# A change to a kernel

A Trainium2 kernel in raw Bass. Each change is traced through the code before it is run; then its result is given, and at the end why.

## The inputs

From the reference program:

~~~python
kernel_name = 'mk_xattn_ffn_d1_seqx_r4_c09d8c'
~~~

The reference program's inputs, by name, type and shape:

~~~text
x: float32 [8, 100, 256]
ctx_1024: float32 [8, 361, 256]
L0_ffn_ln1_g: float32 [256]
L0_ffn_ln1_b: float32 [256]
L0_ffn_attn_w: float32 [256, 256]
L0_ffn_ln2_g: float32 [256]
L0_ffn_ln2_b: float32 [256]
L0_ffn_gate_w: float32 [8, 256]
L0_ffn_gate_proj: float32 [8, 1024, 256]
L0_ffn_up_proj: float32 [8, 1024, 256]
L0_ffn_down_proj: float32 [8, 256, 1024]
~~~

## The kernel

This version passes the check below. Parts that the changes do not touch are left out, as marked.

~~~python
from contextlib import ExitStack
import concourse.bass as bass
from concourse import mybir
F32 = mybir.dt.float32
BF16 = mybir.dt.bfloat16
U32 = mybir.dt.uint32
I32 = mybir.dt.int32
ALU = mybir.AluOpType
ACT = mybir.ActivationFunctionType
AX_X = mybir.AxisListType.X
NB = 8
J = 100
NI = 361
H = 256
HC = H // 128
F = 1024
FC = F // 128
NE = 8
BR = 25
KB = 16
NK = -(-NI // BR)
CB = 4
CR = CB * BR
NC = -(-NI // CR)
ROWS = [min(CR, NI - c * CR) for c in range(NC)]
BLOCKS = [min(CB, NK - c * CB) for c in range(NC)]
# ... lines 27 to 32 stand in the diff
TOP = 2
# ... lines 34 to 41 stand in the diff
        def sb(name, shape, dt=F32):
            return stack.enter_context(nc.sbuf_tensor(name, shape, dt))
        def sem(name):
            return stack.enter_context(nc.semaphore(name))
# ... lines 46 to 52 stand in the diff
        shared = sb("shared", [128, W * (BR + 1) * 2])
        trail = sb("trail", [128, W, 2 * BR + 1], BF16)
        stage = sb("stage", [128, NC, NB, J])
        ctxn = sb("ctxn", [128, NC, NB, H])
        xs = sb("xs", [128, NB, H])
        xn = sb("xn", [128, NB, H])
        xT = sb("xT", [128, HC, NB, J])
        attn_w = sb("attn_w", [128, HC, H])
        gate_w = sb("gate_w", [128, HC, NE])
        ln_w = sb("ln_w", [128, 4, HC])
        ident = sb("ident", [128, 128])
# ... lines 64 to 73 stand in the diff
        step_in = sb("step_in", [128, 2, 2 * BR], BF16)
        top = sb("top", [128, NB, 8])
        logit = sb("logit", [128, NB, NE])
        topi = sb("topi", [128, NB, 8], U32)
        topf = sb("topf", [128, NB, 2])
        tops = sb("tops", [128, NB, 2])
# ... lines 80 to 82 left out
        before = sb("before", [128, ST], BF16)
# ... lines 84 to 89 left out
        ends = sb("ends", [128, NE])
        base = sb("base", [128, NE])
        place = sb("place", [128, NB, NE])
# ... lines 93 to 98 stand in the diff
        wrap = sb("wrap", [128, 2, NT])
# ... lines 100 to 107 stand in the diff
        row_in = flat[:, 2048:2560].rearrange("p (q h) -> p q h", q=2)
        flat = big[:, :, :].rearrange("p r w -> p (r w)")
# ... lines 110 to 116 stand in the diff
        xsq = cost[:, :, :].rearrange("p s r -> p (s r)")[:, BR + 1:BR + 1 + HC * NB * J].rearrange(
            "p (c b j) -> p c b j", c=HC, b=NB)
        bb = xn[0:CR, :, :].rearrange("p b h -> p (b h)")[:, 0:NB * J].rearrange("p (h n) -> p h n", h=2)
        half = shared[:, :].bitcast(BF16)
        NA = W * (BR + 1) * 2
# ... lines 122 to 130 stand in the diff
        s_cn = [sem(f"ctx_n_loaded{c}") for c in range(NC)]
        s_small = sem("small_loaded")
        s_w = [sem(f"expert_loaded{i}") for i in range(RING)]
        s_pool = sem("constants_ready")
        s_v = sem("vector_step")
        s_var = sem("variances_ready")
        s_std = sem("std_ready")
        s_norm = sem("normed_ready")
        s_tr = sem("transposed")
        s_trc = sem("transposed_copied")
# ... lines 141 to 146 left out
        s_skew = [sem(f"distances_skewed{c}") for c in range(NC)]
        s_rows = [sem(f"distance_rows_stored{c}") for c in range(NC)]
        s_prow = [sem(f"path_rows_stored{c}") for c in range(NC)]
        s_back = sem("path_steps")
        s_path = sem("path_copied")
# ... lines 152 to 162 stand in the diff
        s_sig = sem("gate_weights")
        s_gu = sem("gate_up_ready")
        s_silu = sem("silu_ready")
        s_hid = sem("hidden_ready")
        s_ht = sem("hidden_turned")
# ... lines 168 to 191 stand in the diff
        def _(sp):
            sp.dma_start(xs[0:J, :, :], x).then_inc(s_x, 16)
            for c in range(NC):
                n, o = ROWS[c], HC * NB * c * CR
                sp.dma_start(shared[:, o:o + HC * NB * n], ctx_t[:, o:o + HC * NB * n]).then_inc(s_ct[c], 16)
                sp.dma_start(ctxn[0:n, c, :, :], ctx_n[c * CR:c * CR + n, :, :]).then_inc(s_cn[c], 16)
            sp.dma_start(attn_w[:, :, :], attn_t).then_inc(s_small, 16)
            sp.dma_start(gate_w[:, :, :], gate_t).then_inc(s_small, 16)
            sp.dma_start(ln_w[:, :, :], ln).then_inc(s_small, 16)
            sp.wait_ge(s_pool, POOL_EARLY)
            for c in range(NC):
                sp.wait_ge(s_rows[c], 16)
# ... lines 204 to 207 left out
            def load_expert(e):
                r = weights[:, e % RING, :]
                n = HC * F
                sp.dma_start(r[:, 0:n], gate_proj[e]).then_inc(s_w[e % RING], 16)
                sp.dma_start(r[:, n:2 * n], up_proj[e]).then_inc(s_w[e % RING], 16)
# ... lines 213 to 236 stand in the diff
                sp.wait_ge(s_down, last_tile * 2 + 1)
                load_expert(e)
                sp.wait_ge(s_w[e % RING], 48 * (e // RING + 1))
                sp.sem_inc(s_ready, 1)
        @block.gpsimd
        def _(pool):
            pool.memset(ident[:, :], 0.0).then_inc(s_pool, 1)
            pool.memset(eps[:, :], EPS).then_inc(s_pool, 1)
            pool.wait_ge(s_pool, 2)
            pool.affine_select(out=ident[:, :], in_=ident[:, :], compare_op=ALU.not_equal, fill=1.0,
                               base=0, pattern=[[-1, 128]], channel_multiplier=1).then_inc(s_pool, 1)
            pool.memset(quarter[:, :], 0.25).then_inc(s_pool, 1)
            pool.memset(stage[:, NC - 1, :, :], 0.0).then_inc(s_pool, 1)
            pool.memset(big[:, :, :], BIG).then_inc(s_pool, 1)
            pool.memset(cost[:, 0, :], BIG).then_inc(s_pool, 1)
            pool.iota(iota_e[:, :], pattern=[[1, NE]], base=0, channel_multiplier=0,
                      allow_small_or_imprecise_dtypes=True).then_inc(s_pool, 1)
            pool.iota(steps[:, :], pattern=[[ST, MT]], base=0, channel_multiplier=0,
                      allow_small_or_imprecise_dtypes=True).then_inc(s_pool, 1)
            pool.iota(tile_no[:, :], pattern=[[1, NT]], base=0, channel_multiplier=0,
                      allow_small_or_imprecise_dtypes=True).then_inc(s_pool, 1)
# ... lines 258 to 300 stand in the diff
                    nc.scalar.activation(xT[:, c, G * h:G * h + G, :],
                                         bank[2 * c + h][:, 0:G * J].rearrange("p (b j) -> p b j", b=G),
                                         ACT.Copy, scale=-2.0).then_inc(s_trc, 1)
            def row_norms(c):
                act.wait_ge(s_cn[c], 16)
                for b in range(NB):
                    if c + b:
                        act.wait_ge(s_aa, c * NB + b)
                    nc.scalar.activation(sq[0:ROWS[c], :], ctxn[0:ROWS[c], c, b, :], ACT.Square,
                                         accum_out=aa[0:ROWS[c], c, b:b + 1]).then_inc(s_aa, 1)
            row_norms(0)
            for c in range(NC):
                if c + 1 < NC:
                    row_norms(c + 1)
                for h in range(2):
                    act.wait_ge(s_sqd, 2 * c + h + 1)
                    v = stage[0:ROWS[c], c, G * h:G * h + G, :]
                    nc.scalar.activation(v, v, ACT.Sqrt).then_inc(s_dist, 1)
                act.wait_ge(s_dist, 2 * c + 2)
                if c == NC - 1:
                    act.wait_ge(s_pool, POOL_EARLY)
                nr = BLOCKS[c] * BR
                act.dma_start(rows_out[c * CR:c * CR + nr, :, :], stage[0:nr, c, :, :]).then_inc(s_rows[c], 16)
            for s0, s1 in COPIES:
                act.wait_ge(s_back, W - s0)
# ... lines 326 to 352 stand in the diff
                act.wait_ge(s_gu, n + 1)
                if not isinstance(n, int) or n >= 2:
                    act.wait_ge(s_hid, n - 1)
                nc.scalar.activation(act_g[:, q, :], bank[q][:, :], ACT.Silu).then_inc(s_silu, 1)
            def copy_hidden(n, q):
                act.wait_ge(s_ht, n + 1)
                if not isinstance(n, int) or n >= 2:
# ... lines 360 to 378 stand in the diff
                tile(2 * i + 1, 1)
                tile(2 * i + 2, 0)
            silu(2 * NT - 1, 1)
# ... lines 382 to 384 left out
        def _(dve):
            done = [0]
            def link(ins):
# ... lines 388 to 408 stand in the diff
                    dve.wait_ge(s_trc, HC * h + c + 1)
                    v = xT[:, c, G * h:G * h + G, :]
                    nc.vector.tensor_tensor(xsq[:, c, G * h:G * h + G, :], v, v, ALU.mult).then_inc(s_xsq, 1)
            dve.wait_ge(s_pool, POOL_EARLY)
# ... lines 413 to 427 left out
            dve.wait_ge(s_pool, POOL_EARLY)
# ... lines 429 to 434 left out
            for s in range(W):
                if s % CB == 0 and s // CB < NC:
                    dve.wait_ge(s_skew[s // CB], 16 * BLOCKS[s // CB])
                nc.vector.stream_shuffle(cost[:, s + 1, 0:1], cost[:, s, BR:BR + 1],
                                         [(p & 16) | ((p - 1) & 15) for p in range(32)]).then_inc(s_v, 1)
                nc.vector.tensor_tensor(best[:, s % 2, :], cost[:, s, 0:BR], cost[:, s, 1:BR + 1], ALU.min).then_inc(s_v, 1)
# ... lines 441 to 444 left out
            dve.wait_ge(s_pool, POOL_ALL)
# ... lines 446 to 461 left out
            for s in reversed(range(W)):
                if s < W - 1:
                    nc.vector.stream_shuffle(trail[:, s, 0:1], trail[:, s + 1, 2 * BR:2 * BR + 1], down).then_inc(s_v, 1)
                    t = trail[:, s + 1, 0:2]
                    pair = bass.AP(tensor=t.tensor, offset=t.offset, ap=[list(t.ap[0]), [2, BR], [2, 2]])
                    nc.vector.tensor_tensor(step0.rearrange("p (r t) -> p r t", t=2), pair,
                                            goes[:, s + 1, 0:BR, :], ALU.mult).then_inc(s_v, 1)
                    done[0] += 2
                    dve.wait_ge(s_v, done[0])
                nc.vector.tensor_tensor_scan(trail[:, s, 1:2 * BR + 1],
# ... lines 472 to 510 stand in the diff
            link(last)
            for b in range(NB):
                nc.vector.max_index(out=topi[0:J, b, :], in_max=top[0:J, b, :], in_values=logit[0:J, b, :])
            nc.vector.tensor_tensor(tops[0:J, :, 0], top[0:J, :, 0], top[0:J, :, 1], ALU.subtract)
            nc.vector.tensor_tensor(tops[0:J, :, 1], top[0:J, :, 1], top[0:J, :, 0], ALU.subtract).then_inc(s_dif, 1)
            dve.wait_ge(s_dif, 1)
            link(nc.vector.tensor_copy(topf[0:J, :, :], topi[0:J, :, 0:2]))
            for k in range(TOP):
                last = nc.vector.tensor_tensor(picked[0:J, k, :, :], iota_e[0:J, :].unsqueeze(1).to_broadcast([J, NB, NE]),
                                               topf[0:J, :, k:k + 1].to_broadcast([J, NB, NE]), ALU.is_equal)
# ... lines 521 to 530 stand in the diff
                                         steps[:, :].unsqueeze(1).to_broadcast([128, NE, MT]), ALU.is_gt))
            link(nc.vector.tensor_reduce(tiles[:, :], more[:, :, :], AX_X, ALU.add))
            link(nc.vector.tensor_tensor_scan(ends[:, :], tiles[:, :], zero8[:, :], 0.0, ALU.add, ALU.add))
            link(nc.vector.tensor_tensor(base[:, :], ends[:, :], tiles[:, :], ALU.subtract))
            link(nc.vector.tensor_scalar(base[:, :], base[:, :], float(ST), None, ALU.mult))
            link(nc.vector.tensor_tensor(place[0:J, :, :], bank[7][0:J, 0:NB * NE].rearrange("p (b e) -> p b e", b=NB),
                                         base[0:J, :].unsqueeze(1).to_broadcast([J, NB, NE]), ALU.add))
            for k in range(TOP):
# ... lines 539 to 545 stand in the diff
            link(nc.vector.tensor_scalar(tile_e[:, :], tile_e[:, :], float(NE - 1), None, ALU.min))
            nc.vector.tensor_scalar(wrap[:, 0, :], tile_e[:, :], float(RING), -float(RING), ALU.is_ge, ALU.mult)
            link(nc.vector.tensor_scalar(wrap[:, 1, :], tile_e[:, :], float(2 * RING), -float(RING), ALU.is_ge, ALU.mult))
            link(nc.vector.tensor_tensor(wrap[:, 0, :], wrap[:, 0, :], wrap[:, 1, :], ALU.add))
            link(nc.vector.tensor_tensor(tile_w[:, :], wrap[:, 0, :], tile_e[:, :], ALU.add))
# ... lines 551 to 556 stand in the diff
                    dve.wait_ge(s_gu, 2 * t - 2)
                for c in range(HC):
# ... lines 559 to 561 left out
            def hidden(n, q):
# ... lines 563 to 565 left out
                nc.vector.tensor_tensor(hid[:, q, :], act_g[:, q, :], bank[2 + q][:, :], ALU.mult).then_inc(s_hid, 1)
            def scale(t, p):
# ... lines 568 to 574 stand in the diff
            hidden(0, 0)
# ... lines 576 to 585 stand in the diff
                scale(t - 1, 1 - p)
                hidden(2 * t + 2, 0)
# ... lines 588 to 596 left out
        def _(pe):
            pe.wait_ge(s_pool, POOL_FIRST)
            for h in range(2):
                for c in range(HC):
# ... lines 601 to 604 left out
                    last.then_inc(s_tr, 1)
            for n in range(2 * NC):
# ... lines 607 to 609 left out
                pe.wait_ge(s_trc, HC * h + HC)
# ... lines 611 to 618 left out
                if c == 0:
                    pe.wait_ge(s_xsq, HC * h + HC)
                    for kc in range(HC):
                        last = nc.tensor.matmul(bank[h][0:CR, 0:G * J], quarter[:, :],
                                                xsq[:, kc, G * h:G * h + G, :].rearrange("p b j -> p (b j)"),
                                                start=(kc == 0), stop=(kc == HC - 1))
                    last.then_inc(s_bb, 1)
# ... lines 626 to 663 stand in the diff
            for d in range(1, NB):
                nc.tensor.matmul(bank[7][0:J, d * NE:NB * NE], ones[0:J, 0:J], chosen_f[:, 0:(NB - d) * NE],
                                 start=False, stop=(d == NB - 1))
            for b in range(NB):
# ... lines 668 to 681 stand in the diff
                    last = nc.tensor.transpose(bank[7][:, c * ST:(c + 1) * ST],
                                               row_in[:, p, c * 128:(c + 1) * 128],
                                               ident[:, :])
                last.then_inc(s_in_t, 1)
# ... lines 686 to 707 left out
            def down(n, q, t, p, at):
# ... lines 709 to 711 left out
                for f in range(4):
                    o = 2 * HC * F + (4 * q + f) * H
# ... lines 714 to 724 stand in the diff
                if not isinstance(t, int) or t < NT - 1:
# ... lines 726 to 738 stand in the diff
    import numpy as np
    import concourse.bacc as bacc
# ... lines 741 to 761 left out
        args.append(nc.dram_tensor(name, a.shape, mybir.dt.from_np(a.dtype), kind="ExternalInput").ap())
    args.append(nc.dram_tensor("out", (NB * J + ST, H), F32, kind="ExternalOutput").ap())
    align_and_route(nc, *args)
    got = run_bass_kernel_spmd(nc, [arrays], core_ids=[0]).results[0]["out"]
    return np.ascontiguousarray(got[0:NB * J].reshape(NB, J, H))
~~~

## The check

Each version is built for the chip and then run in the instruction-level simulator with its race detector on. The run must end, and the outputs must be finite and agree with the reference within bounds. A version can fail by a data race, a semaphore race, a deadlock, NaN or inf, wrong values, a read of memory that it has not written, or a refusal by the build. The simulator fills memory that was never written with NaN and refuses most reads of bytes that still belong to an earlier tile. The race detector takes semaphore waits and drains, with what follows from them, as order. Queue order serves between TensorE's matmuls and transposes, except in the row-tile case below; on another engine it does not order a compute instruction's write after an earlier compute instruction's read, whatever the distance. It also counts as data races, when nothing orders them, two engines on one PSUM bank and 32-partition quadrant, reads included; two matmuls from different row tiles of one tiling mode into one bank and quadrant; and two Pool instructions in which different Q7 cores both read or both write the same 16 partitions, the cores being counted from each operand's start partition. A wait on an engine's compute instruction covers its earlier compute instructions. Most reads of SBUF or PSUM bytes last written under another tensor's name are refused, padding included.

## Change 1, to the kernel above

~~~diff
--- before.py
+++ after.py
@@ -27,6 +27,8 @@
 W = J + NK - 1
 END_K, END_R = (NI - 1) // BR, (NI - 1) % BR
 G = 4
+PG = NB // 2
+LAG = [0, 1, 2, 3, 4]
 BIG = 1e30
 EPS = 1e-5
 RING = 3
@@ -34,8 +36,6 @@
 ST = 128
 NT = (TOP * NB * J + NE * (ST - 1)) // ST
 MT = -(-NB * J // ST)
-ROW = H + 4
-ID, W2, WD, E1 = H, H + 1, H + 2, H + 3
 EW = 3 * HC * F
 def align_and_route(nc, x, ctx_t, ctx_n, ln, attn_t, gate_t, gate_proj, up_proj, down_proj, out):
     with ExitStack() as stack:
@@ -46,7 +46,7 @@
         bank = [stack.enter_context(nc.psum_tensor(f"bank{i}", [128, 512], F32)) for i in range(8)]
         rows_out = nc.dram_tensor("distance_rows", (NK * BR, NB, J), F32, kind="Internal").ap()
         rows_back = nc.dram_tensor("path_rows", (NK * BR, NB, J), F32, kind="Internal").ap()
-        routed = nc.dram_tensor("routed_rows", (NT * ST, ROW), F32, kind="Internal").ap()
+        normed = nc.dram_tensor("normed_rows", (NB * J, H), F32, kind="Internal").ap()
         weights = sb("weights", [128, RING, EW])
         big = sb("big", [128, BR, W])
         cost = sb("cost", [128, W + 1, BR + 1])
@@ -64,10 +64,11 @@
         quarter = sb("quarter", [128, CR])
         seed = sb("seed", [128, 2 * BR], BF16)
         first = sb("first", [128, 2])
-        bn6 = sb("bn6", [128, NB, 6])
-        mv = sb("mv", [128, NB, 2])
-        std = sb("std", [128, NB])
-        rstd = sb("rstd", [128, NB])
+        bn6 = sb("bn6", [128, 3, NB, 6])
+        mv = sb("mv", [128, 3, NB, 2])
+        std = sb("std", [128, 3, NB])
+        rstd = sb("rstd", [128, 3, NB])
+        shift = sb("shift", [128, 3, NB])
         aa = sb("aa", [128, NC, NB])
         eps = sb("eps", [128, 1])
         best = sb("best", [128, 2, BR])
@@ -93,6 +94,8 @@
         hit = sb("hit", [128, TOP, NB, NE])
         placef = sb("placef", [128, TOP, NB])
         slot = sb("slot", [128, TOP, NB], U32)
+        inner = sb("inner", [128, TOP, NB])
+        outer = sb("outer", [128, TOP, NB])
         tile_no = sb("tile_no", [128, NT])
         passed = sb("passed", [128, NT, NE])
         tile_e = sb("tile_e", [128, NT])
@@ -100,8 +103,15 @@
         tile_w = sb("tile_w", [128, NT])
         table = sb("table", [1, 2, NT], I32)
         ends_i = sb("ends_i", [1, NE], I32)
-        blank = sb("blank", [128, ROW])
+        row_no = sb("row_no", [128, ST])
+        tile_first = sb("tile_first", [128, NT])
+        token_1 = sb("token_1", [128, TOP, NB])
+        behind = sb("behind", [128, 1])
         slot_w = sb("slot_w", [128, NT])
+        slot_t = sb("slot_t", [128, NT])
+        empty = sb("empty", [128, NT])
+        fetch = sb("fetch", [128, NT], U32)
+        target = sb("target", [128, NT], U32)
         flat = cost[:, :, :].rearrange("p s r -> p (s r)")
         act_g = flat[:, 0:1024].rearrange("p (q f) -> p q f", q=2)
         hid = flat[:, 1024:2048].rearrange("p (q f) -> p q f", q=2)
@@ -110,7 +120,6 @@
         hidT = flat[:, 0:1024].rearrange("p (q f s) -> p q f s", q=2, f=4)
         tT = flat[:, 1024:1536].rearrange("p (q c s) -> p q c s", q=2, c=HC)
         scaled = flat[:, 1536:2048].rearrange("p (q h) -> p q h", q=2)
-        token = sb("token", [128, 2], U32)
         ctxT = [shared[:, HC * NB * c * CR:HC * NB * (c * CR + ROWS[c])].rearrange("p (k b r) -> p k b r", k=HC, b=NB)
                 for c in range(NC)]
         sq = cost[:, :, :].rearrange("p s r -> p (s r)")[:, 2048:2048 + H]
@@ -122,9 +131,12 @@
         ups = half[:, 0:NA].rearrange("p (s r t) -> p s r t", s=W, t=2)
         goes = half[:, NA:2 * NA].rearrange("p (s r t) -> p s r t", s=W, t=2)
         spare = ctxn[:, :, :, :].rearrange("p c b h -> p (c b h)")
-        zs = spare[:, 0:NB * ROW].rearrange("p (b h) -> p b h", b=NB)
-        hs = spare[:, NB * ROW:NB * (ROW + H)].rearrange("p (b h) -> p b h", b=NB)
-        rows = shared[:, 0:NT * ROW].rearrange("p (t h) -> p t h", t=NT)
+        zs = spare[:, 0:NB * H].rearrange("p (b h) -> p b h", b=NB)
+        hs = spare[:, NB * H:2 * NB * H].rearrange("p (b h) -> p b h", b=NB)
+        n = TOP * NB
+        match = shared[:, 0:n * ST].rearrange("p (n s) -> p n s", n=n)
+        in_tile = shared[:, n * (ST + 2 * NT):n * (ST + 3 * NT)].rearrange("p (n t) -> p n t", n=n)
+        marks = shared[:, n * ST:n * (ST + 2 * NT)].rearrange("p (n k t) -> p n k t", n=n, k=2)
         wflat = weights[:, :, :].rearrange("p r n -> p (r n)")
         s_x = sem("x_loaded")
         s_ct = [sem(f"ctx_t_loaded{c}") for c in range(NC)]
@@ -152,11 +164,18 @@
         s_unskew = [sem(f"path_staged{c}") for c in range(NC)]
         s_exp = sem("expanded")
         s_x2 = sem("residual_added")
+        s_mv = [sem(f"variances{n}") for n in range(3)]
+        s_dev = [sem(f"deviations{n}") for n in range(3)]
+        s_scale = [None, sem("scales1"), sem("scales2")]
         s_y = sem("second_norm")
         s_z = sem("third_norm")
+        s_zt = sem("third_norm_turned")
+        s_ztc = sem("third_norm_copied")
         s_att = sem("attn_ready")
         s_h = sem("h_ready")
         s_t = sem("t_ready")
+        s_tt = sem("t_turned")
+        s_ttc = sem("t_copied")
         s_log = sem("logits_ready")
         s_sum = sem("x_plus_h_ready")
         s_dif = sem("gate_difference")
@@ -168,24 +187,23 @@
         s_htc = sem("hidden_copied")
         s_down = sem("down_ready")
         s_o = sem("tile_scaled")
-        s_rin = sem("tile_rows_copied")
         s_in = sem("tile_inputs_ready")
         s_in_t = sem("tile_inputs_turned")
         s_ready = sem("experts_ready")
-        s_blank = sem("routed_rows_cleared")
         s_rank = sem("ranks_ready")
         s_pick = sem("choices_for_ranks")
-        s_slot = sem("slots_ready")
+        s_match = sem("slots_matched")
+        s_marks = sem("slots_filled")
+        s_index = sem("slot_tokens_ready")
+        s_saved = sem("normed_rows_stored")
         s_table = sem("tables_ready")
-        s_scat = sem("rows_routed")
-        s_load = [sem(f"routed_rows_loaded{i}") for i in range(NT // 4)]
-        s_tiles = sem("tiles_on_chip")
+        s_row = [sem(f"tile_rows_loaded{p}") for p in range(2)]
         s_init = sem("output_started")
         s_added = sem("tile_added")
         block = stack.enter_context(nc.Block())
         POOL_FIRST = 4
         POOL_EARLY = 7
-        POOL_ALL = POOL_EARLY + 12
+        POOL_ALL = POOL_EARLY + 15
         COPIES = [(76, W), (44, 76), (12, 44), (8, 12), (4, 8), (0, 4)]
         D_BANK = [4, 5, 6, 7, 2, 3]
         @block.sync
@@ -213,24 +231,25 @@
                 sp.dma_start(r[:, 2 * n:3 * n], down_proj[e]).then_inc(s_w[e % RING], 16)
             for e in range(RING):
                 load_expert(e)
+            def stage_path(c):
+                sp.wait_ge(s_prow[c], 16 * BLOCKS[c])
+                nr = BLOCKS[c] * BR
+                sp.dma_start(stage[0:nr, c, :, :], rows_back[c * CR:c * CR + nr, :, :]).then_inc(s_unskew[c], 16)
             for n, c in enumerate(reversed(range(NC))):
                 sp.wait_ge(s_path, len(COPIES) - NC + 1 + n)
                 for k in range(c * CB, c * CB + BLOCKS[c]):
                     sp.dma_start(rows_back[k * BR:(k + 1) * BR, :, :].rearrange("r b j -> b r j"),
                                  big[k:128:KB, :, k:k + J]).then_inc(s_prow[c], 16)
+                if c < NC - 1:
+                    stage_path(c + 1)
+            stage_path(0)
             for e in range(RING):
                 sp.wait_ge(s_w[e], 48)
                 sp.sem_inc(s_ready, 1)
-            sp.wait_ge(s_sum, 1)
+            sp.wait_ge(s_t, PG)
+            sp.dma_start(normed.rearrange("(b j) h -> j b h", b=NB), zs[0:J, :, :]).then_inc(s_saved, 16)
+            sp.wait_ge(s_sum, PG)
             sp.dma_start(out[0:NB * J, :].rearrange("(b j) h -> j b h", b=NB), xs[0:J, :, :]).then_inc(s_init, 16)
-            sp.wait_ge(s_scat, 16 * TOP * NB)
-            for i in range(NT // 4):
-                sp.dma_start(rows[:, 4 * i:4 * i + 4, :],
-                             routed[4 * i * ST:4 * (i + 1) * ST, :].rearrange("(t p) h -> p t h", p=ST)
-                             ).then_inc(s_load[i], 16)
-            for i in range(NT // 4):
-                sp.wait_ge(s_load[i], 16)
-                sp.sem_inc(s_tiles, 4)
             sp.wait_ge(s_table, 1)
             for e in range(RING, NE):
                 last_tile = sp.value_load(ends_i[0:1, e - RING:e - RING + 1], min_val=0, max_val=NT)
@@ -258,43 +277,51 @@
             pool.memset(zero8[:, :], 0.0).then_inc(s_pool, 1)
             pool.memset(ones[:, :], 1.0).then_inc(s_pool, 1)
             pool.memset(before[:, :], 1.0).then_inc(s_pool, 1)
-            pool.memset(blank[:, :], 0.0).then_inc(s_pool, 1)
-            pool.wait_ge(s_pool, POOL_EARLY + 7)
+            pool.iota(row_no[:, :], pattern=[[1, ST]], base=0, channel_multiplier=0,
+                      allow_small_or_imprecise_dtypes=True).then_inc(s_pool, 1)
+            pool.iota(tile_first[:, :], pattern=[[ST, NT]], base=0, channel_multiplier=0,
+                      allow_small_or_imprecise_dtypes=True).then_inc(s_pool, 1)
+            for k in range(TOP):
+                pool.iota(token_1[:, k, :], pattern=[[J, NB]], base=1, channel_multiplier=1,
+                          allow_small_or_imprecise_dtypes=True).then_inc(s_pool, 1)
+            pool.iota(behind[:, :], pattern=[[0, 1]], base=NB * J + 1, channel_multiplier=1,
+                      allow_small_or_imprecise_dtypes=True).then_inc(s_pool, 1)
+            pool.wait_ge(s_pool, POOL_EARLY + 11)
             pool.affine_select(out=before[:, :], in_=before[:, :], compare_op=ALU.is_gt, fill=0.0,
                                base=0, pattern=[[1, ST]], channel_multiplier=-1).then_inc(s_pool, 1)
-            pool.iota(blank[:, ID:ID + 1], pattern=[[0, 1]], base=NB * J, channel_multiplier=1,
-                      allow_small_or_imprecise_dtypes=True).then_inc(s_pool, 1)
-            pool.wait_ge(s_pool, POOL_EARLY + 9)
-            for t in range(NT):
-                pool.dma_start(routed[t * ST:(t + 1) * ST, :], blank[:, :]).then_inc(s_blank, 16)
             pool.wait_ge(s_dot, 2 * NC)
             pool.memset(ups[:, :, :, 1], 1.0).then_inc(s_pool, 1)
             pool.memset(ups[:, W - 1, 0, 0:1], 0.0).then_inc(s_pool, 1)
             pool.memset(goes[:, W - 1, 0, 0:1], 0.0).then_inc(s_pool, 1)
-            pool.wait_ge(s_exp, NB)
-            pool.iota(zs[:, :, ID], pattern=[[J, NB]], base=0, channel_multiplier=1,
-                      allow_small_or_imprecise_dtypes=True).then_inc(s_pool, 1)
-            pool.wait_ge(s_pool, POOL_ALL + 1)
-            pool.wait_ge(s_blank, 16 * NT)
-            pool.wait_ge(s_slot, 1)
-            for b in range(NB):
-                for k in range(TOP):
-                    pool.indirect_dma_start(routed[:, :], bass.IndirectOffsetOnAxis(ap=slot[0:J, k, b:b + 1], axis=0),
-                                            zs[0:J, b, :], None).then_inc(s_scat, 16)
+            for g in range(PG):
+                pool.wait_ge(s_h, g + 1)
+                pool.tensor_tensor(xs[0:J, 2 * g:2 * g + 2, :], xs[0:J, 2 * g:2 * g + 2, :],
+                                   hs[0:J, 2 * g:2 * g + 2, :], ALU.add).then_inc(s_sum, 1)
+            def fetch_rows(t):
+                if t >= 2:
+                    pool.wait_ge(s_in_t, t - 1)
+                pool.indirect_dma_start(row_in[:, t % 2, :], None, normed[:, :],
+                                        bass.IndirectOffsetOnAxis(ap=fetch[:, t:t + 1], axis=0)
+                                        ).then_inc(s_row[t % 2], 16)
+            pool.wait_ge(s_saved, 16)
+            pool.wait_ge(s_index, 1)
+            fetch_rows(0)
+            fetch_rows(1)
             pool.wait_ge(s_init, 16)
             for t in range(NT):
-                p = t % 2
+                if t + 2 < NT:
+                    fetch_rows(t + 2)
                 pool.wait_ge(s_o, t + 1)
                 if t:
                     pool.wait_ge(s_added, 16 * t)
-                pool.indirect_dma_start(out[:, :], bass.IndirectOffsetOnAxis(ap=token[:, p:p + 1], axis=0),
-                                        scaled[:, p, :], None, compute_op=ALU.add).then_inc(s_added, 16)
+                pool.indirect_dma_start(out[:, :], bass.IndirectOffsetOnAxis(ap=target[:, t:t + 1], axis=0),
+                                        scaled[:, t % 2, :], None, compute_op=ALU.add).then_inc(s_added, 16)
             pool.wait_ge(s_added, 16 * NT)
         @block.scalar
         def _(act):
             act.wait_ge(s_var, 1)
             act.wait_ge(s_pool, POOL_FIRST)
-            nc.scalar.activation(std[0:J, :], mv[0:J, :, 1], ACT.Sqrt, bias=eps[0:J, :]).then_inc(s_std, 1)
+            nc.scalar.activation(std[0:J, 0, :], mv[0:J, 0, :, 1], ACT.Sqrt, bias=eps[0:J, :]).then_inc(s_std, 1)
             for h in range(2):
                 for c in range(HC):
                     act.wait_ge(s_tr, HC * h + c + 1)
@@ -326,27 +353,46 @@
                 nc.scalar.activation(big[:, :, s0:s1].rearrange("p r w -> p w r"),
                                      trail[:, s0:s1, 2:2 * BR + 1:2][:, :, ::-1],
                                      ACT.Copy).then_inc(s_path, 1)
-            for c in reversed(range(NC)):
-                nr = BLOCKS[c] * BR
-                act.wait_ge(s_prow[c], 16 * BLOCKS[c])
-                act.dma_start(stage[0:nr, c, :, :], rows_back[c * CR:c * CR + nr, :, :]).then_inc(s_unskew[c], 16)
-            for n in range(3):
-                for g in range(2):
-                    act.wait_ge(s_var, 2 + 2 * n + g)
-                    nc.scalar.activation(std[0:J, G * g:G * g + G], mv[0:J, G * g:G * g + G, 1],
-                                         ACT.Sqrt, bias=eps[0:J, :]).then_inc(s_std, 1)
-                if n == 1:
-                    act.wait_ge(s_small, 48)
-                if n >= 1:
-                    for b in range(NB):
-                        act.wait_ge(s_tr, 4 + (n - 1) * NB + b + 1)
-                        if n == 2:
-                            act.wait_ge(s_att, NB)
-                        for c in range(HC):
-                            last = nc.scalar.activation(xT[:, c, b, :], bank[2 + b % 2][:, c * J:(c + 1) * J],
-                                                        ACT.Identity, scale=ln_w[:, 2 * n - 2, c:c + 1],
-                                                        bias=ln_w[:, 2 * n - 1, c:c + 1])
-                        last.then_inc(s_trc, 1)
+            def deviation(n, g):
+                act.wait_ge(s_mv[n], g + 1)
+                nc.scalar.activation(std[0:J, n, 2 * g:2 * g + 2], mv[0:J, n, 2 * g:2 * g + 2, 1],
+                                     ACT.Sqrt, bias=eps[0:J, :]).then_inc(s_dev[n], 1)
+            def norm(n, g, src, ready):
+                act.wait_ge(s_scale[n], g + 1)
+                for b in (2 * g, 2 * g + 1):
+                    last = nc.scalar.activation(zs[0:J, b, :], src[0:J, b, :], ACT.Identity,
+                                                scale=rstd[0:J, n, b:b + 1], bias=shift[0:J, n, b:b + 1])
+                last.then_inc(ready, 1)
+            def copy_turned(g, first_bank, gain, turned, copied):
+                act.wait_ge(turned, g + 1)
+                for c in range(HC):
+                    last = nc.scalar.activation(xT[:, c, 2 * g:2 * g + 2, :],
+                                                bank[first_bank + g % 2][:, 2 * c * J:2 * (c + 1) * J].rearrange(
+                                                    "p (b j) -> p b j", b=2),
+                                                ACT.Identity, scale=ln_w[:, gain, c:c + 1],
+                                                bias=ln_w[:, gain + 1, c:c + 1])
+                last.then_inc(copied, 1)
+            act.wait_ge(s_small, 48)
+            for turn in range(1, PG + 4):
+                g1, g2, g3 = turn - 1, turn - 2, turn - 4
+                if g1 < PG:
+                    deviation(0, g1)
+                if 0 <= g2 < PG:
+                    deviation(1, g2)
+                if 0 <= g3 < PG:
+                    deviation(2, g3)
+                if 0 <= g2 < PG:
+                    if g2 == 0:
+                        act.wait_ge(s_exp, PG)
+                    norm(1, g2, xn, s_z)
+                if 0 <= g3 < PG:
+                    act.wait_ge(s_zt, g3 + 1)
+                    norm(2, g3, hs, s_t)
+                if 0 <= g2 < PG:
+                    copy_turned(g2, 0, 0, s_zt, s_ztc)
+                if 0 <= g3 < PG:
+                    act.wait_ge(s_att, g3 + 1)
+                    copy_turned(g3, 2, 2, s_tt, s_ttc)
             act.wait_ge(s_dif, 1)
             nc.scalar.activation(tops[0:J, :, :], tops[0:J, :, :], ACT.Sigmoid).then_inc(s_sig, 1)
             def silu(n, q):
@@ -360,19 +406,11 @@
                     act.wait_ge(s_down, n)
                 nc.scalar.activation(hidT[:, q, :, :], bank[4 + q][:, :].rearrange("p (f j) -> p f j", f=4),
                                      ACT.Copy).then_inc(s_htc, 1)
-            def row_copy(t, p):
-                act.wait_ge(s_tiles, t + 1)
-                if not isinstance(t, int) or t >= 2:
-                    act.wait_ge(s_in_t, t - 1)
-                nc.scalar.activation(row_in[:, p, :], rows[:, bass.ds(t, 1), 0:H].rearrange("p a h -> p (a h)"),
-                                     ACT.Copy).then_inc(s_rin, 1)
             def tile(t, p):
-                row_copy(t + 1, 1 - p)
                 silu(2 * t + 1, 1)
                 copy_hidden(2 * t, 0)
                 silu(2 * t + 2, 0)
                 copy_hidden(2 * t + 1, 1)
-            row_copy(0, 0)
             silu(0, 0)
             tile(0, 0)
             with act.Fori(0, (NT - 2) // 2) as i:
@@ -388,21 +426,18 @@
                 done[0] += 1
                 ins.then_inc(s_v, 1)
                 dve.wait_ge(s_v, done[0])
-            def stats(g0, g1):
-                for b in range(g0, g1):
-                    last = nc.vector.bn_stats(out=bn6[0:J, b, :], in_=xs_of[b])
-                link(last)
-                for b in range(g0, g1):
-                    last = nc.vector.bn_aggr(out=mv[0:J, b, :], in_=bn6[0:J, b, :])
-                last.then_inc(s_var, 1)
             dve.wait_ge(s_x, 16)
-            xs_of = [xs[0:J, b, :] for b in range(NB)]
-            stats(0, NB)
+            for b in range(NB):
+                last = nc.vector.bn_stats(out=bn6[0:J, 0, b, :], in_=xs[0:J, b, :])
+            link(last)
+            for b in range(NB):
+                last = nc.vector.bn_aggr(out=mv[0:J, 0, b, :], in_=bn6[0:J, 0, b, :])
+            last.then_inc(s_var, 1)
             dve.wait_ge(s_std, 1)
             dve.wait_ge(s_var, 1)
-            link(nc.vector.reciprocal(rstd[0:J, :], std[0:J, :]))
+            link(nc.vector.reciprocal(rstd[0:J, 0, :], std[0:J, 0, :]))
             for b in range(NB):
-                nc.vector.tensor_scalar(xn[0:J, b, :], xs[0:J, b, :], mv[0:J, b, 0:1], rstd[0:J, b:b + 1],
+                nc.vector.tensor_scalar(xn[0:J, b, :], xs[0:J, b, :], mv[0:J, 0, b, 0:1], rstd[0:J, 0, b:b + 1],
                                         ALU.subtract, ALU.mult).then_inc(s_norm, 1)
             for h in range(2):
                 for c in range(HC):
@@ -472,39 +507,56 @@
                                              ups[:, s, 0:BR, :].rearrange("p r t -> p (r t)"), step0,
                                              trail[:, s, 0:1], ALU.mult, ALU.add).then_inc(s_back, 1)
                 dve.wait_ge(s_back, W - s)
-            for b in range(NB):
-                dve.wait_ge(s_exp, b + 1)
-                nc.vector.tensor_tensor(xs[0:J, b, :], xs[0:J, b, :], bank[b][0:J, 0:H], ALU.add).then_inc(s_x2, 1)
-            srcs = [xs, xn, xn]
-            for n in range(3):
-                if n == 2:
-                    for b in range(NB):
-                        dve.wait_ge(s_att, b + 1)
-                        dve.wait_ge(s_y, b + 1)
-                        nc.vector.tensor_tensor(hs[0:J, b, :], xn[0:J, b, :], bank[4 + b % 2][0:J, 0:H],
-                                                ALU.add).then_inc(s_h, 1)
-                src = [xs, xn, hs][n]
-                dst = [xn, zs, zs][n]
-                up = [s_y, s_z, s_t][n]
-                got = [s_x2, s_y, s_h][n]
-                xs_of = [src[0:J, b, :] for b in range(NB)]
-                dve.wait_ge(got, NB)
-                if n:
-                    dve.wait_ge([None, s_y, s_z][n], NB)
-                for g in range(2):
-                    stats(G * g, G * g + G)
-                    dve.wait_ge(s_std, 2 + 2 * n + g)
-                    dve.wait_ge(s_var, 2 + 2 * n + g)
-                    link(nc.vector.reciprocal(rstd[0:J, G * g:G * g + G], std[0:J, G * g:G * g + G]))
-                    for b in range(G * g, G * g + G):
-                        if n == 2:
-                            dve.wait_ge(s_tr, 4 + b + 1)
-                        nc.vector.tensor_scalar(dst[0:J, b, 0:H], src[0:J, b, :], mv[0:J, b, 0:1], rstd[0:J, b:b + 1],
-                                                ALU.subtract, ALU.mult).then_inc(up, 1)
-            for b in range(NB):
-                last = nc.vector.tensor_tensor(xs[0:J, b, :], xs[0:J, b, :], hs[0:J, b, :], ALU.add)
-            last.then_inc(s_sum, 1)
-            dve.wait_ge(s_log, NB)
+            def two(a, g):
+                return a[0:J, 2 * g:2 * g + 2, :]
+            def pair(i):
+                return bank[i][0:J, :].rearrange("p (b h) -> p b h", b=2)
+            for turn in range(PG + 4):
+                g0, g1, g2, g3, g4 = (turn - n for n in LAG)
+                if g0 < PG:
+                    dve.wait_ge(s_exp, g0 + 1)
+                    nc.vector.tensor_tensor(two(xs, g0), two(xs, g0), pair(4 + g0), ALU.add).then_inc(s_x2, 1)
+                for n, g in ((0, g1), (1, g2), (2, g4)):
+                    if 0 <= g < PG:
+                        dve.wait_ge(s_dev[n], g + 1)
+                        last = nc.vector.reciprocal(rstd[0:J, n, 2 * g:2 * g + 2], std[0:J, n, 2 * g:2 * g + 2])
+                if turn:
+                    link(last)
+                for n, g in ((1, g2), (2, g4)):
+                    if 0 <= g < PG:
+                        dve.wait_ge(s_mv[n], g + 1)
+                        nc.vector.scalar_tensor_tensor(shift[0:J, n, 2 * g:2 * g + 2], mv[0:J, n, 2 * g:2 * g + 2, 0], -1.0,
+                                                       rstd[0:J, n, 2 * g:2 * g + 2], ALU.mult, ALU.mult
+                                                       ).then_inc(s_scale[n], 1)
+                if 0 <= g1 < PG:
+                    dve.wait_ge(s_mv[0], g1 + 1)
+                    for b in (2 * g1, 2 * g1 + 1):
+                        nc.vector.tensor_scalar(xn[0:J, b, :], xs[0:J, b, :], mv[0:J, 0, b, 0:1], rstd[0:J, 0, b:b + 1],
+                                                ALU.subtract, ALU.mult).then_inc(s_y, 1)
+                if g0 < PG:
+                    dve.wait_ge(s_x2, g0 + 1)
+                    for b in (2 * g0, 2 * g0 + 1):
+                        last = nc.vector.bn_stats(out=bn6[0:J, 0, b, :], in_=xs[0:J, b, :])
+                if 0 <= g3 < PG:
+                    dve.wait_ge(s_att, g3 + 1)
+                    dve.wait_ge(s_exp, PG)
+                    nc.vector.tensor_tensor(two(hs, g3), two(xn, g3), pair(4 + g3 % 2), ALU.add).then_inc(s_h, 1)
+                if 0 <= g1 < PG:
+                    dve.wait_ge(s_y, 2 * g1 + 2)
+                    for b in (2 * g1, 2 * g1 + 1):
+                        last = nc.vector.bn_stats(out=bn6[0:J, 1, b, :], in_=xn[0:J, b, :])
+                if 0 <= g3 < PG:
+                    dve.wait_ge(s_h, g3 + 1)
+                    for b in (2 * g3, 2 * g3 + 1):
+                        last = nc.vector.bn_stats(out=bn6[0:J, 2, b, :], in_=hs[0:J, b, :])
+                if turn < PG + 3:
+                    link(last)
+                for n, g in ((0, g0), (1, g1), (2, g3)):
+                    if 0 <= g < PG:
+                        for b in (2 * g, 2 * g + 1):
+                            last = nc.vector.bn_aggr(out=mv[0:J, n, b, :], in_=bn6[0:J, n, b, :])
+                        last.then_inc(s_mv[n], 1)
+            dve.wait_ge(s_log, PG)
             link(nc.vector.tensor_copy(logit[0:J, :, :], bank[6][0:J, 0:NB * NE].rearrange("p (b e) -> p b e", b=NB)))
             for b in range(NB):
                 last = nc.vector.max(out=top[0:J, b, :], in_=logit[0:J, b, :])
@@ -521,10 +573,6 @@
             link(last)
             nc.vector.tensor_tensor(chosen[0:J, :, :], picked[0:J, 0, :, :], picked[0:J, 1, :, :],
                                     ALU.add).then_inc(s_pick, 1)
-            nc.vector.tensor_copy(zs[0:J, :, E1], topf[0:J, :, 0])
-            dve.wait_ge(s_sig, 1)
-            nc.vector.tensor_copy(zs[0:J, :, W2], tops[0:J, :, 1])
-            nc.vector.tensor_tensor(zs[0:J, :, WD], tops[0:J, :, 0], tops[0:J, :, 1], ALU.subtract)
             dve.wait_ge(s_rank, 1)
             link(nc.vector.tensor_copy(count[:, :], bank[7][:, NB * NE:NB * NE + NE]))
             link(nc.vector.tensor_tensor(more[:, :, :], count[:, :].unsqueeze(2).to_broadcast([128, NE, MT]),
@@ -539,7 +587,27 @@
                 last = nc.vector.tensor_tensor(hit[0:J, k, :, :], picked[0:J, k, :, :], place[0:J, :, :], ALU.mult)
             link(last)
             link(nc.vector.tensor_reduce(placef[0:J, :, :], hit[0:J, :, :, :], AX_X, ALU.add))
-            nc.vector.tensor_copy(slot[0:J, :, :], placef[0:J, :, :]).then_inc(s_slot, 1)
+            link(nc.vector.tensor_copy(slot[0:J, :, :], placef[0:J, :, :]))
+            link(nc.vector.tensor_scalar(slot[0:J, :, :], slot[0:J, :, :], ST - 1, None, ALU.bitwise_and))
+            link(nc.vector.tensor_copy(inner[0:J, :, :], slot[0:J, :, :]))
+            link(nc.vector.tensor_tensor(outer[0:J, :, :], placef[0:J, :, :], inner[0:J, :, :], ALU.subtract))
+            n = TOP * NB
+            outer_b = outer[0:J, :, :].rearrange("p k b -> p (k b)").unsqueeze(2).to_broadcast([J, n, NT])
+            link(nc.vector.tensor_tensor(in_tile[0:J, :, :], outer_b,
+                                         tile_first[0:J, :].unsqueeze(1).to_broadcast([J, n, NT]), ALU.is_equal))
+            nc.vector.tensor_tensor(marks[0:J, :, 0, :], in_tile[0:J, :, :],
+                                    token_1[0:J, :, :].rearrange("p k b -> p (k b)").unsqueeze(2).to_broadcast([J, n, NT]),
+                                    ALU.mult)
+            dve.wait_ge(s_sig, 1)
+            for k in range(TOP):
+                o = slice(k * NB, (k + 1) * NB)
+                nc.vector.tensor_tensor(marks[0:J, o, 1, :], in_tile[0:J, o, :],
+                                        tops[0:J, :, k:k + 1].to_broadcast([J, NB, NT]), ALU.mult)
+            for q in range(0, n, 4):
+                nc.vector.tensor_tensor(match[0:J, q:q + 4, :],
+                                        inner[0:J, :, :].rearrange("p k b -> p (k b)")[:, q:q + 4].unsqueeze(2).to_broadcast([J, 4, ST]),
+                                        row_no[0:J, :].unsqueeze(1).to_broadcast([J, 4, ST]),
+                                        ALU.is_equal).then_inc(s_match, 1)
             link(nc.vector.tensor_tensor(passed[:, :, :], ends[:, :].unsqueeze(1).to_broadcast([128, NT, NE]),
                                          tile_no[:, :].unsqueeze(2).to_broadcast([128, NT, NE]), ALU.is_le))
             link(nc.vector.tensor_reduce(tile_e[:, :], passed[:, :, :], AX_X, ALU.add))
@@ -551,6 +619,13 @@
             nc.vector.tensor_scalar(table[:, 1, :], tile_w[0:1, :], float(EW), None, ALU.mult)
             nc.vector.tensor_copy(table[:, 0, :], tile_e[0:1, :])
             nc.vector.tensor_copy(ends_i[:, :], ends[0:1, :]).then_inc(s_table, 1)
+            dve.wait_ge(s_marks, 1)
+            nc.vector.tensor_copy(slot_t[:, :], bank[0][:, 0:NT])
+            link(nc.vector.tensor_copy(slot_w[:, :], bank[0][:, NT:2 * NT]))
+            nc.vector.tensor_scalar(fetch[:, :], slot_t[:, :], 1.0, 0.0, ALU.subtract, ALU.max)
+            link(nc.vector.tensor_scalar(empty[:, :], slot_t[:, :], 0.0, behind[:, :], ALU.is_equal, ALU.mult))
+            nc.vector.scalar_tensor_tensor(target[:, :], empty[:, :], 1.0, slot_t[:, :],
+                                           ALU.subtract, ALU.add).then_inc(s_index, 1)
             def inputs(t, p):
                 dve.wait_ge(s_in_t, t + 1)
                 if not isinstance(t, int) or t >= 2:
@@ -568,7 +643,6 @@
                 dve.wait_ge(s_down, 2 * t + 3)
                 if not isinstance(t, int) or t >= 2:
                     dve.wait_ge(s_added, 16 * (t - 1))
-                nc.vector.tensor_copy(token[:, p:p + 1], rows[:, bass.ds(t, 1), ID])
                 nc.vector.tensor_scalar(scaled[:, p, :], bank[6][:, 0:H], slot_w[:, bass.ds(t, 1)], None,
                                         ALU.mult).then_inc(s_o, 1)
             inputs(0, 0)
@@ -576,10 +650,6 @@
             inputs(1, 1)
             hidden(1, 1)
             hidden(2, 0)
-            dve.wait_ge(s_tiles, NT)
-            link(nc.vector.tensor_tensor(slot_w[:, :], rows[:, :, E1], tile_e[:, :], ALU.is_equal))
-            link(nc.vector.tensor_tensor(slot_w[:, :], rows[:, :, WD], slot_w[:, :], ALU.mult))
-            link(nc.vector.tensor_tensor(slot_w[:, :], rows[:, :, W2], slot_w[:, :], ALU.add))
             def tile(t, p):
                 inputs(t + 1, 1 - p)
                 hidden(2 * t + 1, 1)
@@ -626,38 +696,46 @@
             for c in reversed(range(NC)):
                 pe.wait_ge(s_unskew[c], 16)
                 for b in range(NB):
-                    last = nc.tensor.matmul(bank[b][0:J, 0:H], stage[0:ROWS[c], c, b, :], ctxn[0:ROWS[c], c, b, :],
-                                            start=(c == NC - 1), stop=(c == 0))
-                    if c == 0:
+                    last = nc.tensor.matmul(bank[4 + b // 2][0:J, b % 2 * H:(b % 2 + 1) * H], stage[0:ROWS[c], c, b, :], ctxn[0:ROWS[c], c, b, :],
+                                            start=(c == NC - 1 and b % 2 == 0), stop=(c == 0 and b % 2 == 1))
+                    if c == 0 and b % 2:
                         last.then_inc(s_exp, 1)
-            def turn(n, src_sem):
-                for b in range(NB):
-                    pe.wait_ge(src_sem, b + 1)
-                    if b >= 2:
-                        pe.wait_ge(s_trc, 4 + n * NB + b - 1)
-                    elif n == 0:
-                        pe.wait_ge(s_x2, NB)
-                    for c in range(HC):
-                        last = nc.tensor.transpose(bank[2 + b % 2][:, c * J:(c + 1) * J],
-                                                   zs[0:J, b, c * 128:(c + 1) * 128], ident[0:J, 0:J])
-                    last.then_inc(s_tr, 1)
-            turn(0, s_z)
+            def turn_pair(g, first_bank, ready, turned, copied):
+                pe.wait_ge(ready, g + 1)
+                if g >= 2:
+                    pe.wait_ge(copied, g - 1)
+                for c in range(HC):
+                    for b in range(2):
+                        o = (2 * c + b) * J
+                        last = nc.tensor.transpose(bank[first_bank + g % 2][:, o:o + J],
+                                                   zs[0:J, 2 * g + b, c * 128:(c + 1) * 128], ident[0:J, 0:J])
+                last.then_inc(turned, 1)
             pe.wait_ge(s_small, 48)
-            for b in range(NB):
-                pe.wait_ge(s_trc, 4 + b + 1)
-                if b >= 2:
-                    pe.wait_ge(s_h, b - 1)
-                for c in range(HC):
-                    last = nc.tensor.matmul(bank[4 + b % 2][0:J, 0:H], xT[:, c, b, :], attn_w[:, c, :],
-                                            start=(c == 0), stop=(c == HC - 1))
-                last.then_inc(s_att, 1)
-            turn(1, s_t)
-            for b in range(NB):
-                pe.wait_ge(s_trc, 4 + NB + b + 1)
-                for c in range(HC):
-                    last = nc.tensor.matmul(bank[6][0:J, b * NE:(b + 1) * NE], xT[:, c, b, :], gate_w[:, c, :],
-                                            start=(c == 0), stop=(c == HC - 1))
-                last.then_inc(s_log, 1)
+            for turn in range(2, PG + 4):
+                g2, g3 = turn - 2, turn - 4
+                if g2 < PG:
+                    turn_pair(g2, 0, s_z, s_zt, s_ztc)
+                if 0 <= g3:
+                    turn_pair(g3, 2, s_t, s_tt, s_ttc)
+                if g2 < PG:
+                    pe.wait_ge(s_ztc, g2 + 1)
+                    pe.wait_ge(s_x2, min(g2 + 1, 2))
+                    if g2 >= 2:
+                        pe.wait_ge(s_h, g2 - 1)
+                    for b in range(2):
+                        for c in range(HC):
+                            last = nc.tensor.matmul(bank[4 + g2 % 2][0:J, b * H:(b + 1) * H], xT[:, c, 2 * g2 + b, :],
+                                                    attn_w[:, c, :], start=(c == 0), stop=(c == HC - 1))
+                    last.then_inc(s_att, 1)
+                if 0 <= g3:
+                    pe.wait_ge(s_ttc, g3 + 1)
+                    if g3 == 0:
+                        pe.wait_ge(s_x2, PG)
+                    for b in (2 * g3, 2 * g3 + 1):
+                        for c in range(HC):
+                            last = nc.tensor.matmul(bank[6][0:J, b * NE:(b + 1) * NE], xT[:, c, b, :], gate_w[:, c, :],
+                                                    start=(c == 0), stop=(c == HC - 1))
+                    last.then_inc(s_log, 1)
             pe.wait_ge(s_pick, 1)
             chosen_f = chosen[0:J, :, :].rearrange("p b e -> p (b e)")
             nc.tensor.matmul(bank[7][0:J, 0:NB * NE], before[0:J, 0:J], chosen_f, start=True, stop=False)
@@ -668,14 +746,22 @@
                 last = nc.tensor.matmul(bank[7][:, NB * NE:NB * NE + NE], ones[0:J, :], chosen_f[:, b * NE:(b + 1) * NE],
                                         start=(b == 0), stop=(b == NB - 1))
             last.then_inc(s_rank, 1)
+            n = TOP * NB
+            for i in range(n):
+                pe.wait_ge(s_match, i // 4 + 1)
+                last = nc.tensor.matmul(bank[0][:, 0:2 * NT], match[0:J, i, :],
+                                        marks[0:J, i, :, :].rearrange("p k t -> p (k t)"),
+                                        start=(i == 0), stop=(i == n - 1))
+            last.then_inc(s_marks, 1)
+            pe.wait_ge(s_index, 1)
             pe.wait_ge(s_table, 1)
             pe.sem_inc(s_down, 1)
             def expert(t):
                 return pe.value_load(table[0:1, 0, bass.ds(t, 1)], min_val=0, max_val=NE - 1)
             def place_of(t):
                 return pe.value_load(table[0:1, 1, bass.ds(t, 1)], min_val=0, max_val=(RING - 1) * EW)
-            def turn_in(t, p):
-                pe.wait_ge(s_rin, t + 1)
+            def turn_in(t, p, loads):
+                pe.wait_ge(s_row[p], 16 * loads)
                 if not isinstance(t, int) or t >= 1:
                     pe.wait_ge(s_in, t)
                 for c in range(HC):
@@ -714,11 +800,11 @@
                     last = nc.tensor.matmul(bank[6][:, 0:H], hidT[:, q, f, :],
                                             wflat[:, bass.ds(at + o, H)], start=(q == 0 and f == 0), stop=(q == 1 and f == 3))
                 last.then_inc(s_down, 1)
-            def tile(t, p):
+            def tile(t, p, loads):
                 here = place_of(t)
                 gate_up(2 * t + 1, 1, p, here)
                 if not isinstance(t, int) or t < NT - 1:
-                    turn_in(t + 1, 1 - p)
+                    turn_in(t + 1, 1 - p, loads)
                 turn_hidden(2 * t, 0)
                 if not isinstance(t, int) or t:
                     down(2 * t - 1, 1, t - 1, 1 - p, place_of(t - 1))
@@ -726,13 +812,13 @@
                     first_half(t + 1, 1 - p)
                 turn_hidden(2 * t + 1, 1)
                 down(2 * t, 0, t, p, here)
-            turn_in(0, 0)
+            turn_in(0, 0, 1)
             first_half(0, 0)
-            tile(0, 0)
+            tile(0, 0, 1)
             with pe.Fori(0, (NT - 2) // 2) as i:
-                tile(2 * i + 1, 1)
-                tile(2 * i + 2, 0)
-            tile(NT - 1, 1)
+                tile(2 * i + 1, 1, i + 2)
+                tile(2 * i + 2, 0, i + 2)
+            tile(NT - 1, 1, 0)
             down(2 * NT - 1, 1, NT - 1, 1, place_of(NT - 1))
 def kernel(x, ctx_1024, L0_ffn_ln1_g, L0_ffn_ln1_b, L0_ffn_attn_w, L0_ffn_ln2_g, L0_ffn_ln2_b,
            L0_ffn_gate_w, L0_ffn_gate_proj, L0_ffn_up_proj, L0_ffn_down_proj):
~~~

### Trace

1. The hunks in order.
- Constants: `PG` = 4 and `LAG` added; the `ROW` columns go.
- DRAM: `routed` becomes `normed` (800 x 256).
- SBUF: `bn6`, `mv`, `std`, `rstd` triple; `shift`, `inner`, `outer`, `row_no`, `tile_first`, `token_1`, `behind`, `slot_t`, `empty`, `fetch`, `target` are new; `blank` and `token` go.
- Views: `match`, `marks`, `in_tile` lie in `shared`; `zs` and `hs` in `ctxn`.
- Semaphores: per-norm ones, `s_match`, `s_marks`, `s_index`, `s_saved`, `s_row`; `POOL_ALL` is EARLY+15.
- SP: stages the path rows and stores `normed`.
- Pool: new iotas, residual add into `xs`, gathers into `row_in`, scatter by `target`.
- ACT: pipelined norms; `row_copy` removed.
- DVE: pipelined norms, slot inversion, `slot_w` from PSUM.
- PE: expansion in banks 4-7, turns in 0-3, attention in 4-5, gate in 6, slot matmuls in bank 0, `turn_in` with `loads`.

2. Sizes. NK=15, NC=4, W=114, NT=20, n=16. The `shared` views end at 16*(128+60)=3008 of 5928 floats. `hs` ends at 4096 of 8192. Growth is 1844 bytes for the new and larger tensors, less 1048 for `blank` and `token`: +796 bytes. Printed large tensors make about 203,800 of about 212,800 bytes; the total cannot be formed because some tensors are left out, and the small ones seen are each at most several hundred bytes. No sign of overflow.

3. Pool count. `iota_e`, `steps`, `tile_no`, `zero8`, `ones`, `before` make +6. `row_no`, `tile_first`, two `token_1`, `behind` make +11, which matches `pool.wait_ge(s_pool, POOL_EARLY + 11)`. The select is +12, three memsets +15. DVE's `POOL_ALL` wait covers every iota.

4. Staging. `stage_path(3)` follows the stores of chunk 2; `stage_path(0)` comes last. Each waits `s_prow[c]` at 16*BLOCKS. Is `stage` still read by `rows_out` DMAs? SP waited `s_rows[c]` for every c. PE takes the chunks in order 3..0. Does ACT's later write of `hidT` in `big` lose its order, now that its `s_prow` waits are gone? It waits on `s_ht` from PE, which waited `s_unskew`, issued after `s_prow`. Closed.

5. Expansion in a shared bank. For c=3, b=0, `start` clears bank 4's bits; M=100 covers all four quadrants. b=1 has start false and finds clear bits at columns 256-511, so it overwrites; c=2..0 accumulate in both halves. That is the idiom the Trainium skill's PSUM page gives: `first_mm` only on the first matmul in the bank, groups on disjoint columns. `s_exp` rises after the odd b, so DVE reads bank 4+g0 only after its last write. Closed.

6. Pipeline, possible cycle? DVE turn 0 adds pair 0 and produces `s_mv[0]`=1. ACT turn 1 does `deviation(0,0)`; DVE turn 1 takes its reciprocal, writes `xn`, produces `s_mv[1]`=1. ACT turn 2 does deviations 0/1 and 1/0 before any norm; DVE turn 2 gives `s_scale[1]`=1; ACT gives `s_z`; PE turn 2 turns pair 0, ACT copies, PE gives `s_att`=1. DVE turn 3 needs it and gives `s_h`=1.
Turn 4: DVE needs `s_dev[2]`>=1, given by ACT turn 4 from DVE turn 3's `mv`. ACT then norms pair 2, waits `s_zt`>=1 (long met), norms pair 0. PE turn 4 turns both, waits `s_ztc`>=3, `s_h`>=1 and, for the gate, `s_x2`>=4 from DVE turn 3. ACT `copy_turned(2)` precedes its `s_att`>=1 wait. DVE turn 4 needs `s_att`>=2, from PE turn 3.
Last, turn 7: only the third norm of pair 3; `s_dev[2]`=4 rests on DVE turn 6. Every edge points backwards. Closed.

7. Does `link(last)` ever catch a stale instruction? Turns 1-7 each have a reciprocal (turn 7 through g4=3). Turns 0-6 each have a `bn_stats`; turn 7 skips that link. Sound.

8. Overwrites in the pipeline. `zs` over `ctxn`: ACT waits `s_exp`>=4 before its first norm; DVE does before `hs`. `zs` pair g again: ACT waits `s_zt`>=g+1. `xT` pair g again: ACT waits `s_att`>=g+1. Bank 4 for attention 0: `s_x2`>=1; bank 5: >=2; attention 2 in bank 4: `s_h`>=1. Banks 0-3: `copied`>=g-1. Gate in bank 6: `s_x2`>=4. Pool's write of `xs` pair g waits `s_h`>=g+1, later on DVE than every read of that pair, and a wait covers earlier instructions. Closed.

9. Values. `shift` = mean * -1 * rstd, so scale and bias give (x-mean)*rstd. `copy_turned` reads columns 2cJ..2(c+1)J, written at (2c+b)*J, 400 columns of 512; gains 0/1 and 2/3 match the former `2*n-2`, `2*n-1`.

10. Slot inversion. `slot` is masked with 127, `inner` is its float, `outer` the multiple of 128; `tile_first` holds 128t. Is `bitwise_and` with `ST - 1` legal? Source and output are both U32; the Trainium skill's scalar-operand page says an immediate in raw-bit mode is a raw 32-bit pattern. An int is passed, so 127 is meant as bits; how the builder encodes it is not printed. This remains the soft spot.
`marks` column k=0 holds token+1, k=1 the sigmoid after `s_sig`; order k*NB+b agrees in `inner`, `token_1` and `tops`. Four `s_match` increments serve `i // 4 + 1` = 1..4, and each covers the earlier `marks` writes. Only i=0 starts; the output is [128, 40] in bank 0. PE had waited `s_ztc`>=4, so ACT is off bank 0. One nonzero term per filled slot keeps the integers up to 800.

11. Indices. Filled: `fetch`=token, `empty`=0, `target`=token. Empty: `fetch`=max(-1,0)=0, `target`=801+p-1=800+p, within 928 rows and unique in a DMA; weight 0 times a finite row. The skill's warning about duplicate scatter rows holds off: a token has two different experts, which lie in different tiles. Duplicate gather sources are allowed.

12. Gathers. `normed` is stored after `s_t`>=4; Pool waits `s_saved`>=16. `fetch_rows(2)` waits `s_in_t`>=1, so row 0 was turned. `turn_in(0)` wants `s_row[0]`>=16, `turn_in(1)` `s_row[1]`>=16; in the loop i=0 tiles 2 and 3 want 32; i=4 tiles 10 and 11 want 96, their sixth loads; i=8 tiles 18 and 19 want 160, their tenth. Each parity has one DMA in flight, because the next is issued only after PE consumed the last; no mixed increments. Fetch t+1 is issued before waiting on `s_o`>=t, so PE tile t gets its input: no cycle. Fetch t+2 runs while scatter t-1 is possibly open; they touch different memory.

13. Bank 0 after the slots: DVE copies it before `s_index`, and PE waits `s_index` before gate and up matmuls. `slot_w` is linked. Bank 7's `count` and `place` reads precede both `s_index` and `s_table`. Closed.

14. Weighing. No race, cycle, bad index or unwritten read was found. The riskiest new access is the refill of `row_in` under PE's transposes, closed by `pool.wait_ge(s_in_t, t - 1)`; the small remaining doubt is the mask's immediate. The forecast is that the version passes.

Verdict before the run: it passes the check (chance of passing: 85 in 100).

### Result

The version passed the check.

## Why change 1 passed

A near version failed with a data race:

~~~text
RaceCondition: Single-core race (core 0)
WRITE(shared) without proper synchronization with prior op READ(shared) which is DVE instruction #890, but this WRITE is only synchronized with DVE instructions through #889.
Prior Instruction I-2200 : DVE TensorTensor wait:S[vector_step]>=621 out=[dt.float32@shared_set+2048:[[5928, 100], [40, 16], [1, 20]]] in=[dt.float32@shared_set+2068:[[5928, 100], [40, 16], [1, 20]], dt.float32@token_1_set:[[16, 100], [1, 16], [0, 20]]] op=AluOpType.mult 
[cut]
~~~

From that version to this one:

~~~diff
--- before.py
+++ after.py
@@ -136,4 +136,5 @@
         n = TOP * NB
         match = shared[:, 0:n * ST].rearrange("p (n s) -> p n s", n=n)
+        in_tile = shared[:, n * (ST + 2 * NT):n * (ST + 3 * NT)].rearrange("p (n t) -> p n t", n=n)
         marks = shared[:, n * ST:n * (ST + 2 * NT)].rearrange("p (n k t) -> p n k t", n=n, k=2)
         wflat = weights[:, :, :].rearrange("p r n -> p (r n)")
@@ -593,7 +594,7 @@
             n = TOP * NB
             outer_b = outer[0:J, :, :].rearrange("p k b -> p (k b)").unsqueeze(2).to_broadcast([J, n, NT])
-            link(nc.vector.tensor_tensor(marks[0:J, :, 1, :], outer_b,
+            link(nc.vector.tensor_tensor(in_tile[0:J, :, :], outer_b,
                                          tile_first[0:J, :].unsqueeze(1).to_broadcast([J, n, NT]), ALU.is_equal))
-            nc.vector.tensor_tensor(marks[0:J, :, 0, :], marks[0:J, :, 1, :],
+            nc.vector.tensor_tensor(marks[0:J, :, 0, :], in_tile[0:J, :, :],
                                     token_1[0:J, :, :].rearrange("p k b -> p (k b)").unsqueeze(2).to_broadcast([J, n, NT]),
                                     ALU.mult)
@@ -601,5 +602,5 @@
             for k in range(TOP):
                 o = slice(k * NB, (k + 1) * NB)
-                nc.vector.tensor_tensor(marks[0:J, o, 1, :], marks[0:J, o, 1, :],
+                nc.vector.tensor_tensor(marks[0:J, o, 1, :], in_tile[0:J, o, :],
                                         tops[0:J, :, k:k + 1].to_broadcast([J, NB, NT]), ALU.mult)
             for q in range(0, n, 4):
~~~

The place most likely to break is the 0/1 tile mask, which two kinds of DVE multiply read. Here the mask has its own range, `in_tile`, at floats 2688 to 3007 of `shared`, behind `marks` at 2048 to 2687. `link` orders its write before its readers. The later multiplies write only `marks[0:J, o, 1, :]`, so they overwrite nothing that the token multiply reads.

The near version kept the mask in `marks[0:J, :, 1, :]`. Its message names that read: DVE #890 reads `shared_set+2068`, multiplies by `token_1_set` and writes at +2048. The message cuts off the writing instruction; it is likely the first multiply by `tops` into `marks[0:J, o, 1, :]`. Between them stands only `dve.wait_ge(s_sig, 1)`, which waits on ACT's sigmoid and not on #890. The earlier `link` gives order through #889 and no further.

The deciding rule is the check's: outside TensorE, queue order does not order a compute instruction's write after an earlier compute instruction's read. The Trainium skill calls VectorE's queue strict FIFO and says that the next operation waits for the pipeline to empty, though one that is not held starts earlier. It measures a same-engine hazard only for a read after a write, so whether the near version harms a chip run is unclear; not run.

The trace in hindsight. The forecast was right. Steps 6 to 8 carry the norm pipeline and steps 12 and 13 the gathers and bank 0; their counts hold on recount, among them 32, 96 and 160 for `s_row`. Step 10 checks the layout and the order into PE but never asks whether a later DVE write lands on the mask that the token multiply reads, so the risk shown by the near version was not closed. The pass settles the doubts in step 10 about `ST - 1` as a mask immediate and in step 2 about space, for build and simulator. Step 2 had no complete total because some tensors are left out, and step 10 left the builder's encoding open.

To carry over. When a change builds a mask in a slice of its own result buffer, list every reader of the mask and check that a wait, or for readers on that engine an explicit drain, covers each reader other than the overwriting instruction itself before the same engine overwrites the slice, or that the mask has bytes of its own. A wait on another engine's semaphore between them need not cover that reader.
